# A change to a kernel

A Trainium2 kernel in raw Bass. Each change is traced through the code before it is run; then its result is given, and at the end why.

## The inputs

From the reference program:

~~~python
kernel_name = 'mk_adj_ffn_d2_adj_r2_6a599c'
~~~

The reference program's inputs, by name, type and shape:

~~~text
x: float32 [128, 128, 128]
adj: int32 [128, 128, 128]
L0_gnn_W: float32 [128, 128]
L0_gnn_a_1: float32 [128, 1]
L0_gnn_a_2: float32 [128, 1]
L0_gnn_a_12: float32 [128, 128]
L0_gnn_W_1: float32 [128, 128]
L0_gnn_W_2: float32 [128, 128]
L0_ffn_gate_w: float32 [128, 8]
L0_ffn_gate_b: float32 [8]
L0_ffn_w1: float32 [8, 128, 512]
L0_ffn_b1: float32 [8, 512]
L0_ffn_w2: float32 [8, 512, 128]
L0_ffn_b2: float32 [8, 128]
L1_gnn_W: float32 [128, 128]
L1_gnn_a: float32 [2, 128]
L1_gnn_bias: float32 [128]
L1_ffn_W_gat: float32 [128, 16]
L1_ffn_att_src: float32 [4, 4]
L1_ffn_att_dst: float32 [4, 4]
L1_ffn_b_gat: float32 [16]
L1_ffn_ln_gamma: float32 [16]
L1_ffn_ln_beta: float32 [16]
L1_ffn_W1: float32 [4, 128, 256]
L1_ffn_b1: float32 [4, 256]
L1_ffn_W2: float32 [4, 256, 128]
L1_ffn_b2: float32 [4, 128]
L1_ffn_edge_index: int32 [2, 524288]
~~~

## The kernel

This version passes the check below. Parts that the changes do not touch are left out, as marked.

~~~python
import math
from contextlib import ExitStack
import concourse.bass as bass
from concourse import mybir
ALU = mybir.AluOpType
ACT = mybir.ActivationFunctionType
F32 = mybir.dt.float32
BF16 = mybir.dt.bfloat16
I32 = mybir.dt.int32
U32 = mybir.dt.uint32
AX_X = mybir.AxisListType.X
P = 128
GRAPHS = NODES = FEAT = 128
PER = 4
GROUPS = GRAPHS // PER
WIDE = PER * FEAT
EPS = 1e-5
SLOPE = 0.2
TOKENS = GRAPHS * NODES
EXPERTS = 8
HIDDEN = 512
HC = HIDDEN // P
CAPACITY = (5 * TOKENS + 4 * EXPERTS - 1) // (4 * EXPERTS)
SLOT_GROUPS = CAPACITY // WIDE
EDGES = 524288
COLS = EDGES // P
LOG_COLS = COLS.bit_length() - 1
LOG_EDGES = EDGES.bit_length() - 1
NODE_BIT = TOKENS
LOG_NODES = TOKENS.bit_length() - 1
KEY_INSIDE = 1 << 28
KEY_CLAMPED = 2 << 28
KEY_DROPPED = 3 << 28
FAN = 64
SEARCHES = 2 * NODES
HEADS = 4
TOP_EXPERTS = 4
GAT = HEADS * TOP_EXPERTS
ROW = GAT + HEADS
TAB = ROW + HEADS
WINDOW = 24
PART_TILES = 16
PART = PART_TILES * P
BLOCK = 2 * PART
BLOCKS_MAX = EDGES // BLOCK + 1
UNIT = 4
UNITS = GRAPHS // UNIT
TURNS = 2 * P
ADJ_SLOTS = 4
CLEAR = 640
SLOT = FEAT + 2
NO_TOKEN = 2 * TOKENS
ARENA = 12032
HIDDEN1 = 256
HC1 = HIDDEN1 // P
BIG = 1e30
def ge(engine, semaphore, value):
    if isinstance(value, int) and value <= 0:
        return
    engine.wait_ge(semaphore, value)
def across(ap, n):
    return bass.AP(ap.tensor, 0, [[0, P], [1, n]])
def pipeline(engine, first, step, total=GROUPS, after=0):
    for n in range(first, 4):
        step(n, n % 4)
    with engine.Fori(1, total // 4 - 1) as turn:
        for u in range(4):
            step(turn * 4 + u, u)
    for n in range(total - 4, total + after):
        step(n, n % 4)
def live(n, total=GROUPS):
    return not isinstance(n, int) or 0 <= n < total
def normalise(act, out, x, rstd, shift, g):
    for u in range(PER):
        b = g * PER + u
        last = act.activation(out[:, u, :], x[:, bass.ds(b, 1), :].rearrange("p o f -> p (o f)"), ACT.Identity,
                              bias=shift[:, bass.ds(b, 1)], scale=rstd[:, bass.ds(b, 1)])
    return last
def bn(dve, stats, x, g):
    for v in range(PER):
        q = g * PER + v
        last = dve.bn_stats(stats[:, bass.ds(q, 1), :].rearrange("p o s -> p (o s)"), x[:, bass.ds(q, 1), :].rearrange("p o f -> p (o f)"))
    return last
class Norm:
    def __init__(self, sem, tag, stats, scratch, rstd, shift):
        self.made, self.rooted, self.done = (sem(f"norm_{n}_{tag}") for n in ("step", "root", "done"))
        self.stats, self.scratch, self.rstd, self.shift = stats, scratch, rstd, shift
    def dve_before_root(self, dve):
        s, t = self.scratch, self.stats
        even, odd = t[:, :, 1], t[:, :, 4]
        dve.tensor_tensor(s[:, 0, :], even, odd, ALU.subtract).then_inc(self.made, 1)
        dve.wait_ge(self.made, 1)
        dve.scalar_tensor_tensor(s[:, 1, :], s[:, 0, :], 0.25, s[:, 0, :], ALU.mult, ALU.mult).then_inc(self.made, 1)
        dve.wait_ge(self.made, 2)
        dve.tensor_tensor(s[:, 0, :], t[:, :, 2], t[:, :, 5], ALU.add).then_inc(self.made, 1)
        dve.wait_ge(self.made, 3)
        dve.scalar_tensor_tensor(s[:, 2, :], s[:, 0, :], 1.0 / FEAT, s[:, 1, :], ALU.mult, ALU.add).then_inc(self.made, 1)
        dve.wait_ge(self.made, 4)
        dve.tensor_scalar(s[:, 2, :], s[:, 2, :], EPS, None, ALU.add).then_inc(self.made, 1)
    def act_root(self, act):
        act.wait_ge(self.made, 5)
        act.activation(self.scratch[:, 1, :], self.scratch[:, 2, :], ACT.Sqrt).then_inc(self.rooted, 1)
    def dve_behind_root(self, dve):
        s, t = self.scratch, self.stats
        dve.wait_ge(self.rooted, 1)
        dve.reciprocal(self.rstd[:, :], s[:, 1, :]).then_inc(self.made, 1)
        dve.tensor_tensor(s[:, 0, :], t[:, :, 1], t[:, :, 4], ALU.add).then_inc(self.made, 1)
        dve.wait_ge(self.made, 7)
        dve.scalar_tensor_tensor(self.shift[:, :], s[:, 0, :], -0.5, self.rstd[:, :], ALU.mult, ALU.mult).then_inc(self.done, 1)
class Attention:
    def __init__(self, sem, layer, x, masked, stats, rstd, shift, ident, w, view, small, banks, masked_s, key_made):
        def s(name):
            return sem(f"g{layer}_{name}")
        self.first = layer == 0
        self.x, self.masked, self.stats, self.rstd, self.shift, self.ident, self.w = x, masked, stats, rstd, shift, ident, w
        self.sides = 2 if self.first else 1
        self.feat, self.featT = view(0, 2, PER, FEAT), view(1024, 2, PER, NODES)
# ... lines 118 to 126 left out
        self.normed, self.turned, self.featT_s, self.asked, self.queries_s, self.righted, self.right_s = map(
            s, ("normed", "turned", "featT", "asked", "queries", "righted", "right"))
# ... lines 129 to 133 left out
    def act(self, act):
        pipeline(act, -4, lambda n, u: self.act_step(act, n, u), after=1)
# ... lines 136 to 173 left out
    def pe(self, pe):
        pipeline(pe, -3, lambda n, u: self.pe_step(pe, n, u))
    def pe_step(self, pe, n, u):
# ... lines 177 to 214 left out
            if live(a):
                f = self.featT[:, (u + 3) % 2, :, :]
                pe.wait_ge(self.featT_s, a + 1)
                if self.first:
                    ge(pe, self.queries_s, a)
                    pe.matmul(self.b_queries[:, :, :], w["bilinear"], f, start=True, stop=True).then_inc(self.asked, 1)
                ge(pe, self.right_s, a)
                for v in range(PER):
                    last = pe.matmul(self.b_right[:, v, :, :], f[:, v, :], w["other"], start=True, stop=True)
                last.then_inc(self.righted, 1)
    def dve_held(self, dve, m):
# ... lines 226 to 230 left out
        for v in range(PER):
# ... lines 232 to 234 left out
            else:
                q = self.x[:, m * PER + v, :]
                last = dve.scalar_tensor_tensor(q, self.b_near[:, v, :], self.share[:, v:v + 1], q, ALU.mult, ALU.add)
        last.then_inc(self.held if self.first else self.updated, 1)
    def dve_scores(self, dve, b):
        if not live(b):
            return
        dve.wait_ge(self.low_s, b + 1)
        ge(dve, self.exped, b - 1)
        dve.tensor_tensor(self.score[:, b % 2, :, :], self.b_score[:, :, :], self.low[:, :, :], ALU.max).then_inc(self.score_s, 1)
        dve.wait_ge(self.score_s, b + 1)
        dve.tensor_reduce(self.below[:, b % 2, :], self.score[:, b % 2, :, :], AX_X, ALU.max, negate=True).then_inc(self.below_s, 1)
    def dve_biased(self, dve, a):
        if not live(a):
            return
        dve.wait_ge(self.righted, a + 1)
        ge(dve, self.out_s, a - 3)
        dve.tensor_tensor(self.right[:, a % 4, :, 0, :], self.b_right[:, :, 0, :],
                          self.w["bias"].unsqueeze(1).to_broadcast([P, PER, FEAT]), ALU.add).then_inc(self.right_s, 1)
    def dve_updated(self, dve, m):
        if not live(m):
            return
        mine = self.x[:, m * PER:(m + 1) * PER, :]
        if self.first:
            dve.wait_ge(self.grown_s, m + 1)
            dve.scalar_tensor_tensor(self.out[:, :, :], self.grown[:, :, :], -1.0, self.out[:, :, :], ALU.add, ALU.max).then_inc(self.elu, 1)
            dve.wait_ge(self.elu, m + 1)
            dve.tensor_tensor(mine, mine, self.out[:, :, :], ALU.add).then_inc(self.updated, 1)
        dve.wait_ge(self.updated, m + 1)
        bn(dve, self.stats, self.x, m).then_inc(self.stats_s, 1)
class Projection:
    def __init__(self, sem, tag, x, rstd, shift, ident, weight, cols, into, view, banks, lo=0, turned_in=(0, 1), put_in=(2, 3)):
        self.feat, self.featT = view(lo, 2, PER, FEAT), view(lo + 1024, 2, PER, NODES)
        self.b_featT, self.b_out = ([banks[:, k, :].rearrange("p (v i) -> p v i", v=PER) for k in pair] for pair in (turned_in, put_in))
        self.ahead = len(set(turned_in))
        self.normed, self.turned, self.featT_s, self.projected, self.kept = (
            sem(f"{tag}_{n}") for n in ("normed", "turned", "featT", "projected", "kept"))
        self.x, self.rstd, self.shift, self.ident, self.weight, self.cols, self.into = x, rstd, shift, ident, weight, cols, into
    def act(self, act):
        pipeline(act, -2, lambda n, u: self.act_step(act, n, u))
    def act_step(self, act, n, u):
            a, f = n + 1, n + 2
            if live(a):
                act.wait_ge(self.turned, a + 1)
                ge(act, self.projected, a - 1)
                act.activation(self.featT[:, (u + 1) % 2, :, :], self.b_featT[(u + 1) % 2][:, :, :], ACT.Copy).then_inc(self.featT_s, 1)
            if live(f):
                ge(act, self.turned, f - 1)
                normalise(act, self.feat[:, u % 2, :, :], self.x, self.rstd, self.shift, f).then_inc(self.normed, 1)
    def pe(self, pe):
        pipeline(pe, -1, lambda n, u: self.pe_step(pe, n, u))
    def pe_step(self, pe, n, u):
            a = n + 1
            if live(a):
                pe.wait_ge(self.normed, a + 1)
                ge(pe, self.featT_s, a - self.ahead + 1)
                for v in range(PER):
# ... lines 292 to 299 left out
    def dve(self, dve, n):
        dve.wait_ge(self.projected, n + 1)
        dve.tensor_scalar(self.into[:, n * PER:(n + 1) * PER, :], self.b_out[n % 2][:, :, 0:self.cols], 1.0, None, ALU.mult).then_inc(self.kept, 1)
def front(nc, sem, a, x, stats, scratch, rstd, shift, masked, tab, W, fills, ident, ones, upto, row_id, wanted, counted, found,
          keys_dram, slots_dram, rows_dram, edges_dram, ids_dram, table_dram):
    with ExitStack() as ctx:
        def sb(name, shape, dt=F32):
            return ctx.enter_context(nc.sbuf_tensor(name, shape, dt))
# ... lines 308 to 319 left out
        b1, b2 = sb("b1", [P, 2, HC]), sb("b2", [1, 2, FEAT])
        banks = ctx.enter_context(nc.psum_tensor("banks", [P, 8, 512], F32))
        def view(lo, *shape):
            flat = arena[:, lo:lo + math.prod(shape)]
            names = "abcde"[:len(shape)]
            return flat.rearrange(f"p ({' '.join(names)}) -> p {' '.join(names)}", **dict(zip(names, shape)))
# ... lines 326 to 329 left out
            sem(f"sort_{n}") for n in ("step", "half_ready", "turned", "copied", "sorted", "keys_out", "ids", "ids_out"))
# ... lines 331 to 341 left out
        LAG, CHUNK = 12, GROUPS // 4
# ... lines 343 to 353 left out
        route, exped, ranked, ordered, routed = (sem(f"route_{n}") for n in ("step", "exp", "ranked", "order", "done"))
        sent_feat = view(8944, 2, PER, SLOT)
        sent_normed, sent = sem("sent_normed"), (sem("sent_even"), sem("sent_odd"))
        STEPS = EXPERTS * SLOT_GROUPS
        w1, w2 = view(9984, 2, HIDDEN), view(11008, 2, HC, FEAT)
        RING = 5
        rows = [view(7168 + k * PER * SLOT, PER, SLOT) for k in range(RING)]
        rowsT, hid, res = view(1024, 2, WIDE), view(2048, 2, HC, WIDE), view(6144, 2, PER, FEAT)
        b_rowsT = banks[:, 0, :].rearrange("p (r i) -> p r i", r=PER)
        b_hid, b_res = banks[:, 1:4, :], banks[:, 4:6, :].rearrange("p u (r i) -> p u r i", r=PER)
# ... lines 364 to 371 left out
        BATCH, SEARCH = 8, 8
        def rank_views():
            free = from_to["sorted"][1]
            def part_of(lo, *shape):
                names = "abcd"[:len(shape)]
                return free[:, lo:lo + math.prod(shape)].rearrange(f"p ({' '.join(names)}) -> p {' '.join(names)}", **dict(zip(names, shape)))
            hot_node = free[:, 0:BATCH * P].bitcast(BF16).rearrange("p (u c j) -> p u c j", u=2, c=BATCH)
            hot_graph = free[:, BATCH * P:3 * BATCH * P].bitcast(BF16).rearrange("p (u c j) -> p u c j", u=2, c=BATCH)
            lo = 3 * BATCH * P
            return (hot_node, hot_graph, part_of(lo, 3 * P), part_of(lo + 3 * P, 3 * P).bitcast(I32), part_of(lo + 6 * P, 2, FAN),
                    part_of(lo + 7 * P, 2, FAN).bitcast(I32))
        held, whole, below = (adjacent[:, c, 0:2 * P].bitcast(F32) for c in range(3))
        b_held, b_upto, b_whole = (banks[:, k, 0:2 * P] for k in (0, 1, 2))
        span_s, rank, hot, counted_s, summed, ranked_s = (sem(f"rank_{n}") for n in ("span", "step", "hot", "counted", "summed", "done"))
        flat_adj = adjacent[:, :, :].rearrange("p c f -> p (c f)").bitcast(F32)
        fetched = flat_adj[:, 0:2 * SEARCH * FAN].rearrange("p (u c f) -> p u c f", u=2, c=SEARCH)
        before = flat_adj[:, 2 * SEARCH * FAN:3 * SEARCH * FAN].rearrange("p (c f) -> p c f", c=SEARCH)
        fetched_s, compared, looked = (sem("fetched_even"), sem("fetched_odd")), sem("compared"), sem("looked")
        HALF, LEVELS, BLOCKS = COLS // 2, LOG_EDGES - LOG_COLS, COLS // P
        THERE_AFTER = {1: -1, 2: 4, 3: 10, 4: 17, 5: 24, 6: 31}
        BACK_AFTER = {1: 0, 2: 5, 3: 11, 4: 18, 5: 26, 6: 33}
        FIRST_THERE, FIRST_BACK = 20, 22
        ROW_STEPS = 1 + 2 * ((LOG_COLS - 1) // 2) + 1
        from_to = {}
        block = ctx.enter_context(nc.Block())
        REPEAT = 16
        def clears(table):
            return -(-(math.prod(table.shape) // P) // (CLEAR * REPEAT))
        def clear(sp, table, done):
            flat = table.rearrange("(p r) d -> p (r d)", p=P)
            width = math.gcd(flat.shape[1], CLEAR)
            for c in range(clears(table)):
                part = flat[:, c * CLEAR * REPEAT:min((c + 1) * CLEAR * REPEAT, flat.shape[1])].rearrange("p (r w) -> p r w", w=width)
                sp.dma_start(part, zeros[:, 0:width].unsqueeze(1).to_broadcast(list(part.shape))).then_inc(done, 16)
        @block.vector
        def _(dve):
            steps = [0]
            def step(ins):
                ins.then_inc(made, 1)
                steps[0] += 1
            def join():
                dve.wait_ge(made, steps[0])
            def link(ins):
                step(ins)
                join()
            def both_ways(k, j, a, b):
                c, m, n = 1 << j, 1 << (k - 1 - j), COLS >> (k + 1)
                va = a[:, :].rearrange("p (n d m t c) -> p n d m t c", n=n, d=2, m=m, t=2, c=c)
                vb = b[:, :].rearrange("p (n d m t c) -> p n d m t c", n=n, d=2, m=m, t=2, c=c)
                for d in (0, 1):
                    ops = (ALU.max, ALU.min) if d else (ALU.min, ALU.max)
                    for t in (0, 1):
                        step(dve.tensor_tensor(vb[:, :, d, :, t, :], va[:, :, d, :, 0, :], va[:, :, d, :, 1, :], ops[t]))
                join()
            def upwards(a, b, c):
                va = a.rearrange("p (m t c) -> p m t c", t=2, c=c)
                vb = b.rearrange("p (m t c) -> p m t c", t=2, c=c)
                for t, op in ((0, ALU.min), (1, ALU.max)):
                    step(dve.tensor_tensor(vb[:, :, t, :], va[:, :, 0, :], va[:, :, 1, :], op))
                join()
# ... lines 432 to 478 left out
            def advance(count):
                for _ in range(count):
                    next(sorter, None)
# ... lines 482 to 525 left out
            def link2(ins):
                ins.then_inc(route, 1)
                asked[0] += 1
                dve.wait_ge(route, asked[0])
            def wide(ap):
                return ap.unsqueeze(2).to_broadcast([P, GRAPHS, EXPERTS])
            def each(ap):
                return ap.unsqueeze(1).to_broadcast([P, GRAPHS, EXPERTS])
# ... lines 534 to 538 left out
            L = logits[:, :, :]
# ... lines 540 to 567 left out
            def combine(n):
                dve.wait_ge(came[n % 2], 16 * (n // 2 + 1))
                mine = x[:, n * PER:(n + 1) * PER, :]
                dve.tensor_tensor(mine, mine, got[:, n % 2, :, :], ALU.add).then_inc(added, 1)
                dve.wait_ge(added, n + 1)
                bn(dve, stats, x, n).then_inc(got_stats, 1)
# ... lines 574 to 597 left out
            dve.tensor_copy(held[:, :], b_held).then_inc(rank, 1)
            dve.wait_ge(summed, 2)
            rows_f = found[:, 1, :]
            link(dve.tensor_copy(whole[:, :], b_whole))
# ... lines 602 to 615 left out
            def search():
                n = searched[0]
                searched[0] += 1
                cols = slice(n * SEARCH, (n + 1) * SEARCH)
                dve.wait_ge(fetched_s[n % 2], 16 * SEARCH * (n // 2 + 1))
                dve.tensor_tensor(before[:, :, :], fetched[:, n % 2, :, :],
                                  wanted[:, cols].unsqueeze(2).to_broadcast([P, SEARCH, FAN]), ALU.is_lt).then_inc(compared, 1)
                dve.wait_ge(compared, n + 1)
                dve.tensor_reduce(counts[:, cols], before[:, :, :], AX_X, ALU.add).then_inc(looked, 1)
                dve.wait_ge(looked, n + 1)
            for n in range(-3, GROUPS + 1):
# ... lines 627 to 656 left out
        def _(sp):
            sp.dma_start(ping[:, :].bitcast(I32), a["edges"][0, :].rearrange("(p f) -> p f", p=P)).then_inc(edges_in, 16)
            sp.dma_start(pong[:, :].bitcast(I32), a["edges"][1, :].rearrange("(p f) -> p f", p=P)).then_inc(edges_in, 16)
            sp.dma_start(gat_w[:, 0:GAT], a["gat_w"]).then_inc(gat_in, 16)
            sp.dma_start(att[:, :, :], bass.AP(a["att"].tensor, 0, [[0, P], [1, 2 * GAT]]).rearrange("p (a c) -> p a c", a=2)).then_inc(gat_in, 16)
            sp.dma_start(x[:, :, :], a["x"]).then_inc(x_in, 16)
            sp.dma_start(gate_w[:, :], a["gate_w"]).then_inc(gate_in, 16)
# ... lines 664 to 697 left out
        def _(pe):
            def there_or_back(n):
                pe.wait_ge(half_ready, n + 1)
                for k in range(4):
                    ge(pe, copied, 4 * n + k - 1)
                    for v in range(PER):
                        blk = n % 2 * BLOCKS // 2 + k * PER + v
                        last = pe.transpose(banks[:, 6 + k % 2, v * P:(v + 1) * P], from_to[n][0][:, blk * P:(blk + 1) * P], ident)
                    last.then_inc(turned, 1)
            def turns(level, half):
                for h in (0, 1):
                    there_or_back(4 * level + 2 * half + h)
# ... lines 710 to 714 left out
            for lhs, to in ((upto, incl), (ones, total)):
                for h in (0, 1):
                    cols = slice(h * part_g, (h + 1) * part_g)
                    pe.matmul(to[:, cols, :], lhs[:, :], chosen[:, cols, :], start=True, stop=True).then_inc(ranked, 1)
            turns(0, 0)
            turns(0, 1)
            def turn_rows(m):
                pe.wait_ge(rows_in[m % RING], 16 * (m // RING + 1))
                ge(pe, rowsT_s, m)
                for r in range(PER):
                    last = pe.transpose(b_rowsT[:, r, :], rows[m % RING][:, r, 0:FEAT], ident)
                last.then_inc(rows_turned, 1)
            def hidden(m):
                e = m // SLOT_GROUPS
                pe.wait_ge(w_in[e % 2], 64 * (e // 2 + 1))
                pe.wait_ge(rowsT_s, m + 1)
                for c in range(HC):
                    at = m * HC + c
                    ge(pe, hid_s, at - 2)
                    pe.matmul(b_hid[:, at % 3, :], w1[:, e % 2, c * P:(c + 1) * P], rowsT[:, m % 2, :], start=True, stop=True).then_inc(hid_mm, 1)
            def results(n):
                e = n // SLOT_GROUPS
                pe.wait_ge(hid_s, (n + 1) * HC)
                ge(pe, res_s, n - 1)
                pe.matmul(b_res[:, n % 2, :, :], ones[0:1, :], b2[:, e % 2, :].unsqueeze(1).to_broadcast([1, PER, FEAT]), start=True, stop=False)
                for r in range(PER):
                    for c in range(HC):
                        last = pe.matmul(b_res[:, n % 2, r, :], hid[:, n % 2, c, r * P:(r + 1) * P], w2[:, e % 2, c, :], start=False,
                                         stop=(r == PER - 1 and c == HC - 1))
                last.then_inc(res_mm, 1)
# ... lines 745 to 766 left out
            pe.wait_ge(rank, 1)
            pe.matmul(b_upto, upto[:, :], held[:, :], start=True, stop=True).then_inc(summed, 1)
            pe.matmul(b_whole, ones[:, :], held[:, :], start=True, stop=True).then_inc(summed, 1)
            pe.wait_ge(ranked_s, 1)
            pe.wait_ge(gat_made, 2)
# ... lines 772 to 775 left out
        def _(act):
            def there_or_back(n):
                for k in range(4):
                    at = n % 2 * HALF + k * 512
                    act.wait_ge(turned, 4 * n + k + 1)
                    act.activation(from_to[n][1][:, at:at + 512], banks[:, 6 + k % 2, :], ACT.Copy).then_inc(copied, 1)
            def turns(level, half):
                for h in (0, 1):
                    there_or_back(4 * level + 2 * half + h)
# ... lines 785 to 803 left out
            def copy_rows(m):
                act.wait_ge(rows_turned, m + 1)
                ge(act, hid_mm, (m - 1) * HC)
                act.activation(rowsT[:, m % 2, :], b_rowsT[:, :, :].rearrange("p r i -> p (r i)"), ACT.Copy).then_inc(rowsT_s, 1)
                if m >= 4:
                    act.wait_ge(res_out[m % 2], 16 * PER * ((m - 4) // 2 + 1))
                act.activation(token_of[:, m % 4, :].unsqueeze(2), rows[m % RING][:, :, FEAT:FEAT + 1], ACT.Copy, bias=float(NO_TOKEN), scale=-1.0).then_inc(token_s, 1)
            def grow(n):
                e = n // SLOT_GROUPS
                act.wait_ge(w_in[e % 2], 64 * (e // 2 + 1))
                ge(act, res_mm, n - 1)
                for c in range(HC):
                    at = n * HC + c
                    act.wait_ge(hid_mm, at + 1)
                    act.activation(hid[:, n % 2, c, :], b_hid[:, at % 3, :], ACT.Relu, bias=b1[:, e % 2, c:c + 1]).then_inc(hid_s, 1)
            def result(n):
                act.wait_ge(res_mm, n + 1)
                if n >= 2:
                    act.wait_ge(res_out[n % 2], 16 * PER * (n // 2))
                for r in range(PER):
                    last = act.activation(res[:, n % 2, r, :], b_res[:, n % 2, r, :], ACT.Copy, scale=rows[n % RING][:, r, FEAT + 1:SLOT])
                last.then_inc(res_s, 1)
# ... lines 826 to 848 left out
        def _(pool):
# ... lines 850 to 858 left out
            def load(e):
                h = e % 2
                for to, of in ((w1[:, h, :], a["w1"]), (w2[:, h, :, :], a["w2"]), (b1[:, h, :], a["b1T"])):
                    pool.dma_start(to, of[e]).then_inc(w_in[h], 16)
                pool.dma_start(b2[:, h, :], bass.AP(a["b2"].tensor, e * FEAT, [[0, 1], [1, FEAT]])).then_inc(w_in[h], 16)
            load(0)
            load(1)
            pool.wait_ge(slots_clear, clears(slots_dram) * 16)
            pool.wait_ge(routed, 1)
            for n in range(GROUPS):
                pool.wait_ge(sent_normed, n + 1)
                for v in range(PER):
                    q = n * PER + v
                    pool.indirect_dma_start(slots_dram, bass.IndirectOffsetOnAxis(send[:, q:q + 1], 0), sent_feat[:, n % 2, v, :], None,
                                            bounds_check=EXPERTS * CAPACITY - 1, oob_is_err=False).then_inc(sent[n % 2], 16)
            pool.wait_ge(unwritten, clears(rows_dram) * 16)
            for n in range(STEPS):
                pool.wait_ge(res_s, n + 1)
                pool.wait_ge(token_s, n + 1)
                for r in range(PER):
                    pool.indirect_dma_start(rows_dram, bass.IndirectOffsetOnAxis(token_of[:, n % 4, r:r + 1], 0), res[:, n % 2, r, :], None,
                                            bounds_check=TOKENS - 1, oob_is_err=False).then_inc(res_out[n % 2], 16)
                if (n + 1) % SLOT_GROUPS == 0 and n // SLOT_GROUPS + 2 < EXPERTS:
                    load(n // SLOT_GROUPS + 2)
# ... lines 883 to 886 left out
            for n in range(SEARCHES // SEARCH):
                if n >= 2:
                    pool.wait_ge(looked, n - 1)
                for c in range(SEARCH):
                    q = n * SEARCH + c
                    pool.indirect_dma_start(fetched[:, n % 2, c, :], None, keys_dram,
                                            bass.IndirectOffsetOnAxis(row_ids[:, q:q + 1], 0)).then_inc(fetched_s[n % 2], 16)
def edges_and_experts1(nc, sem, a, x, rstd, shift, node, found, counted, source_ids, row_id, table_dram, edges_dram, out, ident, ones):
    E = TOP_EXPERTS
    SPAN = UNIT * NODES
    ROOT_GUESS = float(0x5F3759DF)
    with ExitStack() as ctx:
        def sb(name, shape, dt=F32):
            return ctx.enter_context(nc.sbuf_tensor(name, shape, dt))
        def ps(name, shape):
            return ctx.enter_context(nc.psum_tensor(name, shape, F32))
# ... lines 903 to 907 left out
        reached, through, plan_f = sb("reached", [P, UNITS]), sb("through", [P, 4]), sb("plan_f", [P, 4])
# ... lines 909 to 916 left out
        sc, hide = sb("win_score", [P, UNIT, WINDOW, HEADS]), sb("win_hide", [P, UNIT, WINDOW])
        newtop, fade = sb("win_top", [P, UNIT, HEADS]), sb("win_fade", [P, UNIT, HEADS])
        msg, got, sums, adv = sb("win_msg", [P, UNIT, WINDOW, GAT]), sb("win_got", [P, UNIT, GAT]), sb("win_sums", [P, UNIT, HEADS]), sb("win_adv", [P, UNIT])
        gat_b, gamma, beta = sb("gat_b", [P, GAT]), sb("gat_gamma", [P, GAT]), sb("gat_beta", [P, GAT])
        whole, agg, square = sb("gat_whole", [P, UNIT, HEADS]), sb("gat_agg", [P, UNIT, GAT]), sb("gat_square", [P, UNIT, GAT])
        mean, var, root, half = (sb(f"gat_{n}", [P, UNIT]) for n in ("mean", "var", "root", "half"))
        s4, one, two, val = (sb(n, [P, UNIT, E]) for n in ("s4", "one", "two", "val"))
        first, second, w_first, w_second = (sb(n, [P, UNIT]) for n in ("first_best", "second_best", "first_w", "second_w"))
        pref_i, pref = sb("pref_i", [P, E], I32), sb("pref", [P, E])
        w1, b1 = sb("x1_w1", [P, E, HIDDEN1]), sb("x1_b1", [P, E * HC1])
        w2, b2 = sb("x1_w2", [P, E * HC1, FEAT]), sb("x1_b2", [P, E, FEAT])
        feat, featT = sb("x1_feat", [P, UNIT, FEAT]), sb("x1_featT", [P, SPAN])
        hid, weighed, y = sb("x1_hid", [P, E * HC1, SPAN]), sb("x1_weighed", [P, E, UNIT, FEAT]), sb("x1_y", [P, UNIT, FEAT])
        b_next, b_featT, b_hid, b_res = ps("b_next", [P, 512]), ps("x1_b_featT", [P, UNIT, P]), ps("x1_b_hid", [P, 2, SPAN]), ps("x1_b_res", [P, E, UNIT, FEAT])
        b_most, b_due, b_plan = b_featT[:, 0, :], b_hid[:, 0, 0:UNITS], b_res[:, 0, :, :]
        consts_in, weights_in, drawn = (sem(f"p_{n}") for n in ("consts_in", "weights_in", "drawn"))
        prepared, shifted, spread, turned_plan, planned, init_exp = (sem(f"p_{n}") for n in (
            "prepared", "shifted", "spread", "turned_plan", "planned", "init_exp"))
        ids_in, rows_in, rows_out = ([sem(f"e_{n}{u}") for u in (0, 1)] for n in ("ids_in", "rows_in", "rows_out"))
        picked, win_in, win_late, win_clear, win_seen, win_free = (sem(f"w_{n}") for n in (
            "picked", "in", "late", "clear", "seen", "free"))
        step_s, scored, exped, gap_s, gap_exped = (sem(f"w_{n}") for n in ("step", "scored", "exped", "gap", "gap_exped"))
        normed, turned, featT_s, hid_mm, hid_s, hid_free, res_mm, res_free, summed, out_done = (sem(f"x1_{n}") for n in (
            "normed", "turned", "featT", "hid_mm", "hid", "hid_free", "res_mm", "res_free", "summed", "out_done"))
        block = ctx.enter_context(nc.Block())
        edges_v = edges_dram.rearrange("(s q c) w -> s q (c w)", c=PART_TILES, q=P)
        ids_v = source_ids.rearrange("r (h q c) -> (r h) q c", c=PART_TILES, q=P)
        def bounds(engine):
            beyond = engine.value_load(loops[0:1, 0:1], min_val=0, max_val=EDGES)
            more = engine.value_load(loops[0:1, 1:2], min_val=1, max_val=BLOCKS_MAX - 1)
            rest = engine.value_load(loops[0:1, 2:3], min_val=1, max_val=UNITS)
            return more, rest, rest + beyond // WINDOW * UNITS
        def planned_unit(engine, n):
            return engine.value_load(plan[0:1, 0, bass.ds(n, 1)], min_val=0, max_val=UNITS - 1)
        def planned_left(engine, n):
            return engine.value_load(plan[0:1, 1, bass.ds(n, 1)], min_val=0, max_val=UNITS)
        def take(engine, semaphore, count):
            engine.wait_ge(semaphore, count)
            engine.sem_inc(semaphore, -count)
        marks = {}
        @block.vector
        def _(dve):
            made = [0]
            def link(ins, mark=None):
                ins.then_inc(prepared, 1)
                made[0] += 1
                dve.wait_ge(prepared, made[0])
                marks[mark] = made[0]
            link(dve.memset(due[:, :], 0.0))
            dve.memset(left[:, GRAPHS:GRAPHS + UNIT], 0.0).then_inc(prepared, 1)
            dve.memset(y[:, :, :], 0.0).then_inc(summed, 1)
            made[0] += 1
            dve.wait_ge(prepared, made[0])
# ... lines 970 to 1015 left out
            def heads(ap):
                return ap.unsqueeze(2).to_broadcast([P, GRAPHS, HEADS])
            S, C = self_w[:, :, :], clamp_w[:, :, :]
# ... lines 1019 to 1043 left out
            FULL = [P, UNIT, WINDOW, HEADS]
# ... lines 1045 to 1048 left out
            A, B = agg[:, :, :], square[:, :, :]
            def per16(ap):
                return ap.unsqueeze(2).to_broadcast([P, UNIT, GAT])
            def each16(ap):
                return ap.unsqueeze(1).to_broadcast([P, UNIT, GAT])
            def per4(ap):
                return ap.unsqueeze(2).to_broadcast([P, UNIT, E])
            def turn(came, unit, theirs, after):
                mine, theirs, after = bass.ds(unit * UNIT, UNIT), bass.ds(theirs * UNIT, UNIT), bass.ds(after * UNIT, UNIT)
                done = [0]
                def step(ins):
                    ins.then_inc(step_s, 1)
                    done[0] += 1
                def settle():
                    dve.wait_ge(step_s, done[0])
                def then(ins):
                    step(ins)
                    settle()
                then(dve.tensor_tensor(feat[:, :, :], x[:, mine, :], rstd[:, mine].unsqueeze(2).to_broadcast([P, UNIT, FEAT]), ALU.mult))
                dve.tensor_tensor(feat[:, :, :], feat[:, :, :], shift[:, mine].unsqueeze(2).to_broadcast([P, UNIT, FEAT]), ALU.add).then_inc(normed, 1)
                came()
                dve.sem_inc(win_seen, 1)
                step(dve.tensor_tensor(sc[:, :, :, :], w[:, :, :, GAT:ROW], node[:, mine, ROW:TAB].unsqueeze(2).to_broadcast(FULL), ALU.add))
                step(dve.tensor_tensor(hide[:, :, :], order[:, :].unsqueeze(1).to_broadcast([P, UNIT, WINDOW]),
                                       left[:, theirs].unsqueeze(2).to_broadcast([P, UNIT, WINDOW]), ALU.is_ge))
                settle()
                step(dve.scalar_tensor_tensor(flat, flat, SLOPE, flat, ALU.mult, ALU.max))
                step(dve.tensor_scalar(left[:, theirs], left[:, theirs], -float(WINDOW), None, ALU.add))
                settle()
                step(dve.scalar_tensor_tensor(sc[:, :, :, :], hide[:, :, :].unsqueeze(3).to_broadcast(FULL), -BIG, sc[:, :, :, :], ALU.mult, ALU.add))
                step(dve.tensor_scalar(adv[:, :], left[:, theirs], 0.0, float(WINDOW), ALU.is_gt, ALU.mult))
                settle()
# ... lines 1081 to 1088 left out
                settle()
                dve.tensor_scalar(top[:, mine, :], newtop[:, :, :], 1.0, None, ALU.mult).then_inc(scored, 1)
                take(dve, exped, 2)
                dve.tensor_tensor(msg[:, :, :, :].rearrange("p t k (h e) -> p (t k) h e", h=HEADS),
# ... lines 1093 to 1137 left out
                    if hot is one:
                        then(dve.scalar_tensor_tensor(s4[:, :, :], one[:, :, :], -BIG, s4[:, :, :], ALU.mult, ALU.add))
                take(dve, gap_exped, 1)
                then(dve.tensor_scalar(w_first[:, :], w_second[:, :], 1.0, None, ALU.add))
                then(dve.reciprocal(w_first[:, :], w_first[:, :]))
                then(dve.tensor_tensor(w_second[:, :], w_second[:, :], w_first[:, :], ALU.mult))
                step(dve.tensor_tensor(one[:, :, :], one[:, :, :], per4(w_first[:, :]), ALU.mult))
                step(dve.tensor_tensor(two[:, :, :], two[:, :, :], per4(w_second[:, :]), ALU.mult))
                settle()
                step(dve.tensor_tensor(one[:, :, :], one[:, :, :], two[:, :, :], ALU.add))
                take(dve, res_mm, 1)
                dve.sem_inc(hid_free, 1)
                step(dve.tensor_tensor(weighed[:, :, :, :], b_res[:, :, :, :], b2[:, :, :].unsqueeze(2).to_broadcast([P, E, UNIT, FEAT]), ALU.add))
                settle()
                dve.sem_inc(res_free, 1)
                then(dve.tensor_tensor(weighed[:, :, :, :], weighed[:, :, :, :],
                                       one[:, :, :].rearrange("p v e -> p e v").unsqueeze(3).to_broadcast([P, E, UNIT, FEAT]), ALU.mult))
                then(dve.tensor_tensor(weighed[:, 0:2, :, :], weighed[:, 0:2, :, :], weighed[:, 2:4, :, :], ALU.add))
                then(dve.tensor_tensor(weighed[:, 0, :, :], weighed[:, 0, :, :], weighed[:, 1, :, :], ALU.add))
                take(dve, out_done, 16)
                dve.tensor_tensor(y[:, :, :], weighed[:, 0, :, :], x[:, mine, :], ALU.add).then_inc(summed, 1)
                take(dve, step_s, done[0])
            dve.sem_inc(win_free, 1)
            more, rest, late = bounds(dve)
            def late_came():
                take(dve, win_clear, 1)
                dve.wait_ge(win_late, 16 * UNIT)
            with dve.Fori(0, more) as t:
                turn(lambda: dve.wait_ge(win_in, (t + 1) * (16 * UNIT)), planned_unit(dve, t + 1), planned_left(dve, t + 1), planned_unit(dve, t + 2))
            with dve.Fori(0, late) as m:
                unit = (m + UNITS - rest) & (UNITS - 1)
                turn(late_came, unit, unit, (m + UNITS + 1 - rest) & (UNITS - 1))
        @block.gpsimd
        def _(pool):
# ... lines 1172 to 1177 left out
            pool.affine_select(out=corner[:, :], in_=column_end[:, :], compare_op=ALU.is_ge, fill=0.0, base=0,
                               pattern=[[0, P]], channel_multiplier=-1).then_inc(drawn, 1)
            pool.iota(unit_i[:, :], [[1, UNITS]], base=0, channel_multiplier=0).then_inc(drawn, 1)
            pool.iota(order_i[:, :], [[1, WINDOW]], base=0, channel_multiplier=0).then_inc(drawn, 1)
            pool.iota(pref_i[:, :], [[-1, E]], base=E, channel_multiplier=0).then_inc(drawn, 1)
            def gather(u):
                take(pool, ids_in[u], 16)
                for c in range(PART_TILES):
                    pool.indirect_dma_start(rows[:, u, c, :], None, table_dram,
                                            bass.IndirectOffsetOnAxis(ids[:, u, c:c + 1], 0)).then_inc(rows_in[u], 16)
            def windows(landed):
                take(pool, picked, 1)
                for v in range(UNIT):
                    pool.indirect_dma_start(win[:, v, :], None, edges_dram,
                                            bass.IndirectOffsetOnAxis(win_ids[:, v:v + 1], 0)).then_inc(landed, 16)
            gather(0)
            gather(1)
# ... lines 1195 to 1213 left out
        def _(sp):
            for u in (0, 1):
                sp.dma_start(ids[:, u, :], ids_v[u]).then_inc(ids_in[u], 16)
            sp.dma_start(last_node[:, :], bass.AP(table_dram.tensor, (TOKENS - 1) * TAB, [[0, P], [1, TAB]])).then_inc(consts_in, 16)
            for to, of in ((gat_b, "gat_b"), (gamma, "gamma"), (beta, "beta")):
                sp.dma_start(to[:, :], across(a[of], GAT)).then_inc(consts_in, 16)
            def pass_on(part, u, turn, windows_read):
                sp.wait_ge(rows_in[u], turn * (16 * PART_TILES))
                sp.dma_start(ids[:, u, :], ids_v[bass.ds(part + 2, 1)].rearrange("o q c -> q (o c)")).then_inc(ids_in[u], 16)
                if windows_read:
                    take(sp, win_seen, 1)
                sp.dma_start(edges_v[bass.ds(part, 1)].rearrange("o q f -> q (o f)"), rows[:, u, :, :].rearrange("p c w -> p (c w)")).then_inc(rows_out[u], 16)
            for u in (0, 1):
                pass_on(u, u, 1, False)
# ... lines 1228 to 1234 left out
        @block.scalar
        def _(act):
            for to, of in ((w1[:, :, :], a["w1b"]), (b1[:, :], a["b1b"]), (w2[:, :, :], a["w2b"]),
                           (b2[:, :, :].rearrange("p e d -> p (e d)"), across(a["b2b"], E * FEAT))):
                act.dma_start(to, of).then_inc(weights_in, 16)
            act.wait_ge(weights_in, 64)
            act.wait_ge(prepared, marks["first_terms"])
            act.activation(self_w[:, :, :], self_w[:, :, :], ACT.Exp).then_inc(init_exp, 1)
            act.activation(clamp_w[:, :, :], clamp_w[:, :, :], ACT.Exp).then_inc(init_exp, 1)
            def send(unit):
                take(act, summed, 1)
                act.dma_start(out[:, bass.ds(unit * UNIT, UNIT), :], y[:, :, :]).then_inc(out_done, 16)
            def turn(before):
                take(act, turned, 1)
                act.activation(featT[:, :], b_featT[:, :, :].rearrange("p v i -> p (v i)"), ACT.Copy).then_inc(featT_s, 1)
                take(act, hid_free, 1)
                for c in range(E * HC1):
                    act.wait_ge(hid_mm, c + 1)
                    act.activation(hid[:, c, :], b_hid[:, c % 2, :], ACT.Gelu, bias=b1[:, c:c + 1]).then_inc(hid_s, 1)
                act.sem_inc(hid_mm, -E * HC1)
                send(before)
                take(act, scored, 1)
                act.activation(sc[:, :, :, :], sc[:, :, :, :], ACT.Exp).then_inc(exped, 1)
                act.activation(fade[:, :, :], fade[:, :, :], ACT.Exp).then_inc(exped, 1)
                take(act, gap_s, 1)
                act.activation(w_second[:, :], w_second[:, :], ACT.Exp).then_inc(gap_exped, 1)
            act.wait_ge(planned, 1)
            more, rest, late = bounds(act)
            with act.Fori(0, more) as t:
                turn(planned_unit(act, t))
            with act.Fori(0, late) as m:
                turn((m + 2 * UNITS - 1 - rest) & (UNITS - 1))
            send(UNITS - 1)
            act.wait_ge(out_done, 16)
        @block.tensor
        def _(pe):
            pe.sem_inc(hid_free, 1)
            pe.sem_inc(res_free, 1)
            pe.wait_ge(drawn, 4)
            pe.matmul(b_next[:, 0:2 * GRAPHS], beside[:, :], found[:, 0, 0:2 * GRAPHS], start=True, stop=False)
            pe.matmul(b_next[:, 0:2 * GRAPHS - 1], corner[:, :], found[:, 0, 1:2 * GRAPHS], start=False, stop=False)
            pe.matmul(b_next[:, 2 * GRAPHS - 1:2 * GRAPHS], column_end[:, :], counted, start=False, stop=True).then_inc(shifted, 1)
            pe.wait_ge(prepared, marks["most"])
            pe.transpose(b_most, most[:, :].to_broadcast([P, P]), ident).then_inc(shifted, 1)
            pe.wait_ge(prepared, marks["due"])
            pe.matmul(b_due, ones[:, :], due[:, :], start=True, stop=True).then_inc(spread, 1)
            pe.wait_ge(prepared, marks["plan"])
            for c in range(4):
# ... lines 1283 to 1285 left out
            def turn():
                take(pe, normed, 1)
                for v in range(UNIT):
                    last = pe.transpose(b_featT[:, v, :], feat[:, v, :], ident)
                last.then_inc(turned, 1)
                take(pe, featT_s, 1)
                for c in range(E * HC1):
                    if c >= 2:
                        pe.wait_ge(hid_s, c - 1)
                    pe.matmul(b_hid[:, c % 2, :], w1[:, c // HC1, c % HC1 * P:(c % HC1 + 1) * P], featT[:, :], start=True, stop=True).then_inc(hid_mm, 1)
                take(pe, res_free, 1)
                take(pe, hid_s, E * HC1)
                for e in range(E):
                    for v in range(UNIT):
                        for c in range(HC1):
                            last = pe.matmul(b_res[:, e, v, :], hid[:, e * HC1 + c, v * P:(v + 1) * P], w2[:, e * HC1 + c, :], start=(c == 0), stop=(c == HC1 - 1))
                last.then_inc(res_mm, 1)
            pe.wait_ge(planned, 1)
            more, rest, late = bounds(pe)
            with pe.Fori(0, more):
                turn()
            with pe.Fori(0, late):
                turn()
def build(nc, a, out):
    keys_dram = nc.dram_tensor("keys", (EDGES // FAN, FAN), F32).ap()
    slots_dram = nc.dram_tensor("slots", (EXPERTS * CAPACITY, SLOT), F32).ap()
    rows_dram = nc.dram_tensor("token_results", (TOKENS, FEAT), F32).ap()
    table_dram = nc.dram_tensor("node_table", (TOKENS, TAB), F32).ap()
    ids_dram = nc.dram_tensor("edge_sources", (P + 4 * PART // COLS, COLS), U32).ap()
    edges_dram = nc.dram_tensor("edge_table", (BLOCKS_MAX * BLOCK, ROW), F32).ap()
    with ExitStack() as top:
        in_use = []
        def sem(name):
            in_use.append(nc.alloc_semaphore(name))
            return in_use[-1]
        def renew_semaphores():
            nc.all_engine_barrier()
            nc.clear_and_free_semaphores(in_use)
            in_use.clear()
            nc.all_engine_barrier()
        def keep(name, shape, dt=F32):
            return top.enter_context(nc.sbuf_tensor(name, shape, dt))
        x = keep("x", [P, GRAPHS, FEAT])
        stats = keep("stats", [P, GRAPHS, 6])
        rstd = keep("rstd", [P, GRAPHS])
        shift = keep("shift", [P, GRAPHS])
        scratch = keep("scratch", [P, 3, P])
        ident = keep("ident", [P, P])
        ones = keep("ones", [P, P])
# ... lines 1335 to 1340 left out
        W = {n: keep(n, [P, k]) for n, k in (("bilinear", P), ("key_col", 1), ("query_row0", P), ("both0", 2 * P),
                                             ("query_row1", P), ("key_row1", P), ("other1", P), ("bias1", P))}
        with ExitStack() as ctx:
            def sb(name, shape, dt=F32):
                return ctx.enter_context(nc.sbuf_tensor(name, shape, dt))
# ... lines 1346 to 1348 left out
            ps = ctx.enter_context(nc.psum_tensor("setup_ps", [P, 2, 512], F32))
# ... lines 1350 to 1352 left out
            def _(sp):
                for to, of in ((w0T, a["gnn0_wT"]), (a12, a["gnn0_a12"]), (cols0, a["gnn0_a"]), (w1, a["gnn1_w"]), (cols1, a["gnn1_aT"]),
                               (W["both0"][:, 0:P], a["gnn0_w2"]), (W["both0"][:, P:2 * P], a["gnn0_w1"]), (W["other1"], a["gnn1_wT"]), (W["bias1"], across(a["gnn1_bias"], P))):
                    sp.dma_start(to[:, :], of).then_inc(loaded, 16)
            @block.gpsimd
            def _(pool):
                pool.memset(ident[:, :], 0.0).then_inc(drawn, 1)
                pool.memset(ones[:, :], 1.0).then_inc(drawn, 1)
                pool.iota(row_id[:, :], [[0, 1]], base=0, channel_multiplier=1).then_inc(drawn, 1)
                for c in (0, 1):
# ... lines 1363 to 1371 left out
            def _(pe):
                pe.wait_ge(loaded, 144)
                pe.matmul(ps[:, 0, 0:P], a12[:, :], w0T[:, :], start=True, stop=True).then_inc(prod, 1)
                pe.matmul(ps[:, 0, 128:130], w0T[:, :], cols0[:, :], start=True, stop=True).then_inc(prod, 1)
                pe.matmul(ps[:, 0, 130:132], w1[:, :], cols1[:, :], start=True, stop=True).then_inc(prod, 1)
                pe.wait_ge(made, 1)
                pe.matmul(ps[:, 1, 0:P], m1[:, :], w0T[:, :], start=True, stop=True).then_inc(prod, 1)
            @block.vector
            def _(dve):
# ... lines 1381 to 1404 left out
_OUTS = [((GRAPHS, NODES, FEAT), "float32")]
def kernel(**inputs):
# ... lines 1407 to 1443 left out
    for name, a in laid.items():
        a = _np.ascontiguousarray(a)
        arrays[f"in_{name}_dram"] = a
        args[name] = nc.dram_tensor(f"in_{name}_dram", a.shape, _mybir.dt.from_np(a.dtype), kind="ExternalInput").ap()
    (shape, dtype), = _OUTS
    out = nc.dram_tensor("out_dram", (NODES, GRAPHS, FEAT), _mybir.dt.from_np(_np.dtype(dtype)), kind="ExternalOutput").ap()
# ... lines 1450 to 1453 left out
~~~

## The check

Each version is built for the chip and then run in the instruction-level simulator with its race detector on. The run must end, and the outputs must be finite and agree with the reference within bounds. A version can fail by a data race, a semaphore race, a deadlock, NaN or inf, wrong values, a read of memory that it has not written, or a refusal by the build. The simulator fills memory that was never written with NaN and refuses most reads of bytes that still belong to an earlier tile. The race detector takes semaphore waits and drains, with what follows from them, as order. Queue order serves between TensorE's matmuls and transposes, except in the row-tile case below; on another engine it does not order a compute instruction's write after an earlier compute instruction's read, whatever the distance. It also counts as data races, when nothing orders them, two engines on one PSUM bank and 32-partition quadrant, reads included; two matmuls from different row tiles of one tiling mode into one bank and quadrant; and two Pool instructions in which different Q7 cores both read or both write the same 16 partitions, the cores being counted from each operand's start partition. A wait on an engine's compute instruction covers its earlier compute instructions. Most reads of SBUF or PSUM bytes last written under another tensor's name are refused, padding included.

## Change 1, to the kernel above

~~~diff
--- before.py
+++ after.py
@@ -926,7 +926,7 @@
         w1, b1 = sb("x1_w1", [P, E, HIDDEN1]), sb("x1_b1", [P, E * HC1])
         w2, b2 = sb("x1_w2", [P, E * HC1, FEAT]), sb("x1_b2", [P, E, FEAT])
         feat, featT = sb("x1_feat", [P, UNIT, FEAT]), sb("x1_featT", [P, SPAN])
-        hid, weighed, y = sb("x1_hid", [P, E * HC1, SPAN]), sb("x1_weighed", [P, E, UNIT, FEAT]), sb("x1_y", [P, UNIT, FEAT])
+        hid, weighed, y = sb("x1_hid", [P, E * HC1, SPAN]), sb("x1_weighed", [P, UNIT, FEAT]), sb("x1_y", [P, UNIT, FEAT])
         b_next, b_featT, b_hid, b_res = ps("b_next", [P, 512]), ps("x1_b_featT", [P, UNIT, P]), ps("x1_b_hid", [P, 2, SPAN]), ps("x1_b_res", [P, E, UNIT, FEAT])
         b_most, b_due, b_plan = b_featT[:, 0, :], b_hid[:, 0, 0:UNITS], b_res[:, 0, :, :]
         consts_in, weights_in, drawn = (sem(f"p_{n}") for n in ("consts_in", "weights_in", "drawn"))
@@ -1064,8 +1064,6 @@
                 def then(ins):
                     step(ins)
                     settle()
-                then(dve.tensor_tensor(feat[:, :, :], x[:, mine, :], rstd[:, mine].unsqueeze(2).to_broadcast([P, UNIT, FEAT]), ALU.mult))
-                dve.tensor_tensor(feat[:, :, :], feat[:, :, :], shift[:, mine].unsqueeze(2).to_broadcast([P, UNIT, FEAT]), ALU.add).then_inc(normed, 1)
                 came()
                 dve.sem_inc(win_seen, 1)
                 step(dve.tensor_tensor(sc[:, :, :, :], w[:, :, :, GAT:ROW], node[:, mine, ROW:TAB].unsqueeze(2).to_broadcast(FULL), ALU.add))
@@ -1147,15 +1145,18 @@
                 step(dve.tensor_tensor(one[:, :, :], one[:, :, :], two[:, :, :], ALU.add))
                 take(dve, res_mm, 1)
                 dve.sem_inc(hid_free, 1)
-                step(dve.tensor_tensor(weighed[:, :, :, :], b_res[:, :, :, :], b2[:, :, :].unsqueeze(2).to_broadcast([P, E, UNIT, FEAT]), ALU.add))
                 settle()
+                for e in range(E):
+                    if e == E - 1:
+                        take(dve, out_done, 16)
+                    for v in range(UNIT):
+                        so_far = x[:, bass.ds(unit * UNIT + v, 1), :].rearrange("p o f -> p (o f)") if e == 0 else weighed[:, v, :]
+                        to = y[:, v, :] if e == E - 1 else weighed[:, v, :]
+                        last = dve.scalar_tensor_tensor(to, b_res[:, e, v, :], one[:, v, e:e + 1], so_far, ALU.mult, ALU.add)
+                        step(last)
+                    settle()
+                dve.sem_inc(summed, 1)
                 dve.sem_inc(res_free, 1)
-                then(dve.tensor_tensor(weighed[:, :, :, :], weighed[:, :, :, :],
-                                       one[:, :, :].rearrange("p v e -> p e v").unsqueeze(3).to_broadcast([P, E, UNIT, FEAT]), ALU.mult))
-                then(dve.tensor_tensor(weighed[:, 0:2, :, :], weighed[:, 0:2, :, :], weighed[:, 2:4, :, :], ALU.add))
-                then(dve.tensor_tensor(weighed[:, 0, :, :], weighed[:, 0, :, :], weighed[:, 1, :, :], ALU.add))
-                take(dve, out_done, 16)
-                dve.tensor_tensor(y[:, :, :], weighed[:, 0, :, :], x[:, mine, :], ALU.add).then_inc(summed, 1)
                 take(dve, step_s, done[0])
             dve.sem_inc(win_free, 1)
             more, rest, late = bounds(dve)
@@ -1244,7 +1245,12 @@
             def send(unit):
                 take(act, summed, 1)
                 act.dma_start(out[:, bass.ds(unit * UNIT, UNIT), :], y[:, :, :]).then_inc(out_done, 16)
-            def turn(before):
+            def turn(mine, before):
+                for v in range(UNIT):
+                    b = mine * UNIT + v
+                    last = act.activation(feat[:, v, :], x[:, bass.ds(b, 1), :].rearrange("p o f -> p (o f)"), ACT.Identity,
+                                          bias=shift[:, bass.ds(b, 1)], scale=rstd[:, bass.ds(b, 1)])
+                last.then_inc(normed, 1)
                 take(act, turned, 1)
                 act.activation(featT[:, :], b_featT[:, :, :].rearrange("p v i -> p (v i)"), ACT.Copy).then_inc(featT_s, 1)
                 take(act, hid_free, 1)
@@ -1261,9 +1267,9 @@
             act.wait_ge(planned, 1)
             more, rest, late = bounds(act)
             with act.Fori(0, more) as t:
-                turn(planned_unit(act, t))
+                turn(planned_unit(act, t + 1), planned_unit(act, t))
             with act.Fori(0, late) as m:
-                turn((m + 2 * UNITS - 1 - rest) & (UNITS - 1))
+                turn((m + UNITS - rest) & (UNITS - 1), (m + 2 * UNITS - 1 - rest) & (UNITS - 1))
             send(UNITS - 1)
             act.wait_ge(out_done, 16)
         @block.tensor
@@ -1296,9 +1302,11 @@
                 take(pe, res_free, 1)
                 take(pe, hid_s, E * HC1)
                 for e in range(E):
+                    pe.matmul(b_res[:, e, :, :], ones[0:1, :], b2[0:1, e, :].unsqueeze(1).to_broadcast([1, UNIT, FEAT]), start=True, stop=False)
                     for v in range(UNIT):
                         for c in range(HC1):
-                            last = pe.matmul(b_res[:, e, v, :], hid[:, e * HC1 + c, v * P:(v + 1) * P], w2[:, e * HC1 + c, :], start=(c == 0), stop=(c == HC1 - 1))
+                            last = pe.matmul(b_res[:, e, v, :], hid[:, e * HC1 + c, v * P:(v + 1) * P], w2[:, e * HC1 + c, :], start=False,
+                                             stop=(v == UNIT - 1 and c == HC1 - 1))
                 last.then_inc(res_mm, 1)
             pe.wait_ge(planned, 1)
             more, rest, late = bounds(pe)
~~~

### Trace

1. Hunks in order.
   - `weighed` becomes [P, UNIT, FEAT].
   - The two DVE instructions that made `feat` (one through `step_s`, one incrementing `normed`) go away.
   - The DVE tail changes: the add of `b2`, the product and the tree become 16 `scalar_tensor_tensor` over `b_res`, `one`, `x`, `weighed`, `y`. `take(dve, out_done, 16)` moves into e = 3, and `summed` comes from a `sem_inc`.
   - ACT's `turn(mine, before)` writes `feat` and increments `normed`.
   - The ACT loops pass two units.
   - PE adds a K=1 bias matmul per expert, and the flags become `start=False`.

2. `weighed`. The printed uses are the four `step(last)` rounds, with E = 4 and UNIT = 4. At e=0 `to` is `weighed[:, v, :]` and `so_far` is `x`, so every row is written before it is read. Rounds e=1 and 2 read and write the same row. Round e=3 reads it and writes `y`. A settle ends each round, so each read follows the completed write. In the next turn, e=0 overwrites rows whose last readers were settled in e=3. Shrinking the tensor only frees space.

3. Removed DVE instructions. What went with them was one settle on `step_s` and the `normed` increment. Does anything later need that settle? The previous turn ends with `take(dve, step_s, done[0])`, so every counted step is complete, and `done` restarts at 0. The new first instruction is the wait in `came()`, then the score add and the `hide` compare, neither of which touches `feat`. Lines 1081 to 1088 and 1093 to 1137 are partly left out and carry no change.

4. `feat` on ACT. `act.activation(feat[:, v, :], x[...], ACT.Identity, bias=shift[...], scale=rstd[...])` computes rstd·x + shift, which is what the two DVE instructions computed. `x`, `rstd` and `shift` are kept tensors passed in, and no printed line of this block writes them. The operands are SBUF with [P,1] pointers, legal on ScalarE. `b = mine * UNIT + v` with `bass.ds(b, 1)` has the form `normalise` uses.

5. Unit indices. The first DVE loop works on `planned_unit(dve, t + 1)`, and ACT's mine is `planned_unit(act, t + 1)`. At t=0 both take plan entry 1, and before is entry 0. In the late loop DVE has `(m + UNITS - rest) & (UNITS - 1)` and ACT has the same; with rest=1, m=0 both give 31, and before gives (0+64-1-1)&31 = 30. These agree. ACT reads `plan` after `act.wait_ge(planned, 1)`.

6. Can ACT overwrite `feat` while PE still transposes the last turn? Within turn n ACT does `take(act, turned, 1)`, which the last of the four transposes increments. The next turn's write comes after it on ACT's stream, so the read is complete. In the other direction, `last.then_inc(normed, 1)` sits on the fourth activation, and the wait covers the three before it.

7. `normed` values. Turn 0 goes 0 to 1, and PE's take returns it to 0 before its transposes. ACT's second increment follows `turned`, which follows that take. It never reaches 2, and no wait has two candidate increments.

8. Does making `normed` on ACT close a cycle? Turn n on ACT runs: normed, turned, featT, `hid_free`, hid loop, send (`summed`), scored, exped, `gap_s`, `gap_exped`. DVE turn n runs: came, scored, exped, `gap_s`, `gap_exped`, `res_mm`, `hid_free`, rounds, `out_done` before e=3, `summed`, `res_free`.
   - Turn 0: `hid_free`=1 and `res_free`=1 come from PE, and `summed`=1 from the memset. ACT sends, so `out_done`=16 arrives; DVE takes it in e=3 and `summed` returns to 1.
   - Turn 1: ACT needs `hid_free` from DVE turn 0, which needed only `res_mm` of turn 0, already issued by PE. Its send needs `summed` of DVE turn 0.
   - A middle turn repeats this.
   - At the end, `send(UNITS - 1)` takes the last `summed`, then waits for 16 on `out_done`, which DVE has emptied.
   
   No cycle.

9. `dve.sem_inc(summed, 1)` is a sequencer instruction, so could it fire before `y` has landed? The round's `settle()` just before it waits for the completions of all steps, e=3 included. The increment is therefore behind the writes. `res_free` likewise stands behind every read of `b_res`. The writes of `y` follow `take(dve, out_done, 16)`, which is behind the earlier send's full completion.

10. `one` is combined by a step, and the bare `settle()` after `hid_free` covers it before e=0 uses `one[:, v, e:e + 1]`. Each new instruction has one PSUM tensor (`b_res`) and one SBUF tensor; the scalar is a [P,1] pointer. VectorE allows one PSUM tensor input. Arithmetic: x + Σ one_e·(res_e + b2_e), the old sum in another order. Each in-place update overlaps exactly, element for element.

11. Bias matmul. `ones[0:1, :]` against `b2[0:1, e, :]` broadcast gives [P, 4, 128] = 512 fp32 = 2048 bytes. The PSUM sizes are 1 + 1 + 2 + 4 banks, so `b_res[:, e]` is exactly one bank. `start=True` clears that bank's bits and writes all 512 columns. The eight following matmuls of each expert have `start=False` and, as the Trainium skill's PSUM page states, add where the bit is set. A `start=True` per (e, v) would have cleared the bank; none remains. `stop` falls on v=3, c=1.

12. K=1 next to K=128 in one bank: do different row tiles collide? The K=1 operand starts at partition 0 and so does the full-height one; they are not two row positions of one tiling mode. `results` in the front issues the same pair, `ones[0:1, :]` against a broadcast `b2` followed by full matmuls into that bank, with the same start and stop pattern.

13. Who wrote `b2` before PE reads it? ACT's DMA, `across(a["b2b"], E * FEAT)`, fills all partitions; ACT waits `weights_in` for 64, and PE reaches the bias only after `hid_s` from ACT. `ones` was made in setup and PE already uses it for `b_due`. PE takes `res_free` before the bias, so DVE has finished with all four banks.

14. Reuse of other PE buffers with ACT now leading. PE rewrites `b_featT` after `normed`, which follows ACT's copy; `b_hid` follows `featT_s`, behind the old Gelu reads. ACT's `hid_mm` decrement of 8 precedes its next `normed`, hence PE's next increments.

15. Weighing. No fault was found. The riskiest new access is ACT's rewrite of `feat`, closed by `take(act, turned, 1)`; next is the accumulation over the bias, closed by the single `start=True` per bank. The remaining doubt lies in unseen lines. The forecast is that the version should pass.

Verdict before the run: it passes the check (chance of passing: 90 in 100).

### Result

The version passed the check. It also gave the right result on a Trainium2 chip.

## Why change 1 passed

A near version failed with a data race:

~~~text
PsumBankConflict: PSUM bank conflict (core 0): PE WRITE(x1_b_res) and the earlier DVE READ(x1_b_res) both use PSUM bank 7, partitions 0-31, and nothing orders them: the earlier instruction is DVE instruction #2273 and engine PE is only synchronized with DVE instructions through #2269.
[cut]
~~~

From that version to this one:

~~~diff
--- before.py
+++ after.py
@@ -1154,9 +1154,7 @@
                         to = y[:, v, :] if e == E - 1 else weighed[:, v, :]
                         last = dve.scalar_tensor_tensor(to, b_res[:, e, v, :], one[:, v, e:e + 1], so_far, ALU.mult, ALU.add)
-                        if e < E - 1:
-                            step(last)
-                    if e < E - 1:
-                        settle()
-                last.then_inc(summed, 1)
+                        step(last)
+                    settle()
+                dve.sem_inc(summed, 1)
                 dve.sem_inc(res_free, 1)
                 take(dve, step_s, done[0])
~~~

The fragile place is the hand-back of `b_res` from DVE to PE. `dve.sem_inc(res_free, 1)` rides on no DVE instruction. The Trainium skill's PSUM page says a sequencer-only increment waits for earlier instructions to be dispatched, not completed, so it orders nothing by itself.

Here `step(last)` counts all four instructions of every round, and `settle()` waits for them, e = 3 included, before `dve.sem_inc(summed, 1)` and `dve.sem_inc(res_free, 1)`. PE's `take(pe, res_free, 1)` therefore stands behind the last read, and only then does the `start=True` bias matmul write the bank.

The near version skipped both for the last round, under `if e < E - 1:`, and hung `summed` on the last instruction. That protected `y` but not `b_res`. Its message fits: PE was synchronized through #2269 while the read was #2273, a gap of four, the size of the round that was not settled. Bank 7 is the fourth bank of `b_res`, hence likely `b_res[:, 3]`, if the PSUM tensors are laid out in printed order.

The kernel before the change had the same bare `sem_inc`, protected by `settle()` after its single `b_res` read.

The trace in hindsight. The forecast was right. Step 9 decided it: it asked whether the bare increments could fire early and closed that with the round's `settle()`, for `res_free` too. Step 15 ranks the `feat` rewrite as riskiest, while the near run shows the break at `res_free`.

Step 8 is false in "which needed only `res_mm` of turn 0": before that `sem_inc`, DVE also takes `exped` (2) and `gap_exped` (1) from ACT turn 0. ACT issues both before turn 1, so its finding of no cycle stands.

The pass settles the doubts on the K=1 matmul beside K=128 ones in step 12 and on unit indices in step 5 for these inputs.

To carry over: when the last reads of a PSUM tensor are restructured and a bare `sem_inc` hands the banks back to PE, check that a wait on the completion of every one of those reads, the final round included, or an explicit drain stands before it; an increment attached for another buffer's consumer does not serve when neither the reading engine nor PE waits for it, directly or through another engine that waited for it, before PE writes.
